# A change to a kernel

A Trainium2 kernel in Tile. Each change is traced through the code before it is run; then its result is given, and at the end why.

## The inputs

From the reference program:

~~~python
kernel_name = 'mk_cond_resid_d1_seqx_r2_c37050'
_drawn_inputs = setup_inputs
def setup_inputs(seed: int=0):
    np.random.seed(seed)
    _w = jnp.asarray
    def _rec_inputs():
        import jax
        import jax.numpy as jnp
        _rk = jax.random.key(seed)
        x = 7.22e-05 + 1 * jax.random.normal(jax.random.fold_in(_rk, 1), (8, 512, 1024), jnp.float32)
        _lenS = 512 - jax.random.randint(jax.random.fold_in(_rk, 7), (8,), 0, max(1, 512 // 4) + 1, jnp.int32)
        _lenS2 = 512 - jax.random.randint(jax.random.fold_in(_rk, 8), (8,), 0, max(1, 512 // 4) + 1, jnp.int32)
        cond_2048 = jax.random.bernoulli(jax.random.fold_in(_rk, 11), 0.5063, (8, 1024)).astype(jnp.float32)
        return (x, cond_2048)
    x, cond_2048 = _rec_inputs()
    def _L0_cond_setup():
        import jax, jax.numpy as jnp
        import numpy as np
        NH = 8
        NEG = -1e+30
        key = jax.random.key(seed)
        k1, k2, k3, k4 = jax.random.split(key, 4)
        B, D, T = (4, 512, 1024)
        x = jax.random.normal(k1, (B, D, T), dtype=jnp.float32)
        mask = jax.random.randint(k2, (B, T), 0, 2).astype(jnp.float32)
        lim = float(np.sqrt(6.0 / (D + D)))
        Wq = jax.random.uniform(k3, (D, D), dtype=jnp.float32, minval=-lim, maxval=lim)
        Wo = jax.random.uniform(k4, (D, D), dtype=jnp.float32, minval=-lim, maxval=lim)
        return {'x': x, 'mask': mask, 'Wq': Wq, 'Wo': Wo}
    _L0_cond_all = _L0_cond_setup()
    _L0_cond_in = {k: v for k, v in _L0_cond_all.items() if k in ('Wq', 'Wo')}
    del _L0_cond_all
    return {'x': x, 'cond_2048': cond_2048, 'L0_cond_Wq': _L0_cond_in['Wq'], 'L0_cond_Wo': _L0_cond_in['Wo']}
def setup_inputs(seed=0):
    import zlib
    import numpy as np
    out = dict(_drawn_inputs(seed))
    spreads = {}
    factors = {}
    for name, (base, spread) in spreads.items():
        noise = np.random.default_rng([zlib.crc32(name.encode()), seed]).standard_normal(out[name].shape)
        drawn = base * np.exp(spread * noise) if base else spread * noise
        out[name] = jnp.asarray(drawn.astype(out[name].dtype))
    for name, factor in factors.items():
        out[name] = (out[name] * factor).astype(out[name].dtype)
    return out
~~~

## The kernel

This version passes the check below. Parts that the changes do not touch are left out, as marked.

~~~python
import math
from collections import deque
from contextlib import ExitStack
import concourse.bass as bass
import concourse.tile as tile
from concourse import mybir
from concourse.masks import make_identity
from concourse._compat import with_exitstack
F32 = mybir.dt.float32
I32 = mybir.dt.int32
AF = mybir.ActivationFunctionType
ALU = mybir.AluOpType
AX = mybir.AxisListType
PSUM = bass.MemoryType.PSUM
DRAM = bass.MemoryType.DRAM
NH = 8
NEG = -1e30
# ... lines 18 to 23 stand in the diff
    B, D, T = x.shape
    P = 128
    DK = D // NH
    SCALE = 1.0 / math.sqrt(DK)
    ND = D // P
    NT = T // P
    NB = 512
    NN = T // NB
    G = NB // P
    A = P // Q
    sb = ctx.enter_context(tc.tile_pool(name="gsb", bufs=2))
    ps = ctx.enter_context(tc.tile_pool(name="gps", bufs=2, space=PSUM))
    dr = ctx.enter_context(tc.tile_pool(name="gdr", bufs=2, space=DRAM))
    def bank(name):
        return ps.tile([P, NB], F32, tag="t", name=name, bufs=4)
    xs, cqs, ncs, npens = {}, {}, {}, {}
    def load_batch(b):
        xs[b] = []
        for c in range(ND):
            xt = sb.tile([P, T], F32, tag="x", name=f"x_{b}_{c}", bufs=ND)
            nc.sync.dma_start(xt, x[b, c * P : (c + 1) * P, :])
            xs[b].append(xt)
    def load_mask(b):
        cq = sb.tile([P, NT], F32, tag="cq", name=f"cq_{b}")
        with nc.allow_non_contiguous_dma(reason="a column of the mask"):
            nc.sync.dma_start(cq, mask[b].rearrange("(t p) -> p t", p=P))
        n = sb.tile([P, NB], F32, tag="nc", name=f"nc_{b}")
        for r in range(2):
            nc.sync.dma_start(
                n[r * DK : (r + 1) * DK, :],
                mask[b, r * NB : (r + 1) * NB].partition_broadcast(DK),
            )
        nc.gpsimd.tensor_scalar(n, n, -SCALE, None, ALU.mult)
        npen = sb.tile([P, T], F32, tag="npen", name=f"npen_{b}")
        nc.sync.dma_start(npen, mask[b].partition_broadcast(P))
        nc.gpsimd.tensor_scalar(npen, npen, -1.0, NEG, ALU.add, ALU.mult)
        cqs[b], ncs[b], npens[b] = cq, n, npen
    q2s, k2s, v4s = {}, {}, {}
    def prep_tasks(b, pr):
        nm = f"{b}_{pr}"
        qT = sb.tile([P, T], F32, tag="qT", name=f"qT_{nm}", bufs=1)
        def project(n):
            cols = slice(n * NB, (n + 1) * NB)
            pq = bank(f"pq_{nm}_{n}")
            for dc in range(ND):
                nc.tensor.matmul(
                    pq,
                    wqT[:, dc, pr * P : (pr + 1) * P],
                    xs[b][dc][:, cols],
                    start=(dc == 0),
                    stop=(dc == ND - 1),
                )
            nc.scalar.copy(qT[:, cols], pq)
            if n < NN - 1:
                return
            for h in range(2):
                rows = slice(h * DK, (h + 1) * DK)
                q2 = sb.tile([P, T], F32, tag="q2", name=f"q2_{nm}_{h}", bufs=3)
                nc.sync.dma_start(q2[0:DK, :], qT[rows, :])
                nc.sync.dma_start(q2[DK:P, 0:NB], qT[rows, NB:T])
                nc.sync.dma_start(q2[DK:P, NB:T], qT[rows, 0:NB])
                k2 = sb.tile([P, NB], F32, tag="k2", name=f"k2_{nm}_{h}", bufs=3)
                nc.gpsimd.tensor_tensor(k2, q2[:, 0:NB], ncs[b], ALU.mult)
                q2s[b, pr, h], k2s[b, pr, h] = q2, k2
        def values():
            v = sb.tile([P, T], F32, tag="v", name=f"v_{nm}", bufs=1)
            nc.vector.transpose(
                v.rearrange("p (j b) -> p b j", j=Q), qT.rearrange("p (b j) -> p b j", j=Q)
            )
            vds[b, pr] = dr.tile([P, T], F32, tag="vd", name=f"vd_{nm}", bufs=3)
            nc.sync.dma_start(vds[b, pr], v)
        return [lambda n=n: project(n) for n in range(NN)] + [values]
    vds = {}
    def spread(b, pr, h):
        if (b, pr) not in vds:
            return
        v4 = sb.tile([P, DK, T // Q], F32, tag="v4", name=f"v4_{b}_{pr}_{h}", bufs=2)
        for a in range(A):
            nc.sync.dma_start(
                v4[a * Q : (a + 1) * Q, :, :].rearrange("i (d j) b -> i d (j b)", d=2),
                vds[b, pr][h * DK : (h + 1) * DK, :].rearrange("(d i) n -> i d n", i=Q),
            )
        v4s[b, pr, h] = v4
    es, rs, sums, ris, tes, rbs, cTs, avs = {}, {}, {}, {}, {}, {}, {}, {}
    def scores(u):
        b, pr, h, c = u
        nm = "%d_%d_%d_%d" % u
        q2, k2 = q2s[b, pr, h], k2s[b, pr, h]
        s = ps.tile([P, T], F32, tag="s", name=f"s_{nm}")
        for r in range(2):
            at = (c * P + r * NB) % T
            nc.tensor.matmul(
                s[:, r * NB : (r + 1) * NB],
                q2[r * DK : (r + 1) * DK, at : at + P],
                k2[r * DK : (r + 1) * DK, :],
                start=True,
                stop=True,
            )
        if c == 0:
            sums[b, pr, h] = sb.tile([P, NT], F32, tag="sum", name=f"sum_{nm}")
            rs[b, pr, h] = sb.tile([P, T // Q, NT, Q], F32, tag="r", name=f"r_{nm}")
        e = sb.tile([P, T], F32, tag="e", name=f"e_{nm}", bufs=3)
        least = sb.tile([P, 1], F32, tag="least", name=f"least_{nm}", bufs=4)
        nc.vector.tensor_tensor_reduce(
            e, s, npens[b], cqs[b][:, c : c + 1], BIG, ALU.add, ALU.min, least
        )
        nc.scalar.activation(
            e, e, AF.Exp, bias=least, scale=-1.0, accum_out=sums[b, pr, h][:, c : c + 1]
        )
        es[u] = e
    def turn(u):
        b, pr, h, c = u
        nc.vector.transpose(
            rs[b, pr, h][:, :, c, :], es.pop(u).rearrange("p (b j) -> p b j", j=Q)
        )
    def invert(head):
        ris[head] = sb.tile([P, NT], F32, tag="ri", name="ri_%d_%d_%d" % head)
        nc.vector.reciprocal(ris[head], sums.pop(head))
    def shares(head):
        b, pr, h = head
        nm = "%d_%d_%d" % head
        ri = ris.pop(head)
        pt = bank(f"pr_{nm}")
# ... lines 147 to 151 left out
        if h == 0:
            rbs[b, pr] = sb.tile([P, T], F32, tag="rb", name=f"rb_{nm}", bufs=1)
# ... lines 154 to 157 left out
    def attend(head, part):
        b, pr, h = head
        nm = "%d_%d_%d" % head
        v4, r = v4s[head], rs[head]
        if part == 0:
            avs[head] = [bank(f"av_{nm}_{a}") for a in range(A)]
        av = avs[head]
# ... lines 165 to 175 left out
        if part == 0:
            return
        rows = slice(h * DK, (h + 1) * DK)
        if h == 0:
            tes[b, pr] = [
                sb.tile([P, NT, A, Q], F32, tag=f"te{m}", name=f"te{m}_{nm}", bufs=1)
                for m in range(2)
            ]
            cTs[b, pr] = [
                sb.tile([P, NB], F32, tag="cT", name=f"cT_{nm}_{n}", bufs=10) for n in range(NN)
            ]
        te = tes[b, pr]
        for a in range(A):
            for m in range(2):
                nc.scalar.copy(
                    te[m][rows, :, a, :],
                    av[a][m * DK : (m + 1) * DK, 0 : NT * Q].rearrange("p (c j) -> p c j", j=Q),
                )
        del avs[head], rs[head]
        flat = [te[m].rearrange("p c a j -> p (c a j)") for m in range(2)]
        for n in range(NN):
            cols = slice(n * NB, (n + 1) * NB)
            nc.gpsimd.tensor_tensor(
                flat[0][rows, cols], flat[0][rows, cols], flat[1][rows, cols], ALU.add
            )
            nc.gpsimd.tensor_tensor(
                cTs[b, pr][n][rows, :], flat[0][rows, cols], rbs[b, pr][rows, cols], ALU.mult
            )
        if h == 1 and pr == ND - 1:
            outs.extend(lambda ec=ec, n=n: output(b, ec, n) for n in range(NN) for ec in range(ND))
    def output(b, ec, n):
        nm = f"{b}_{ec}_{n}"
        cols = slice(n * NB, (n + 1) * NB)
        xr = sb.tile([P, NB], F32, tag="xr", name=f"xr_{nm}")
        nc.sync.dma_start(xr, x[b, ec * P : (ec + 1) * P, cols])
        po = bank(f"po_{nm}")
        for dc in range(ND):
            nc.tensor.matmul(
                po,
                woT[:, dc, ec * P : (ec + 1) * P],
                cTs[b, dc][n],
                start=(dc == 0),
                stop=(dc == ND - 1),
            )
        o = sb.tile([P, NB], F32, tag="o", name=f"o_{nm}")
        nc.scalar.copy(o, po)
        nc.gpsimd.tensor_tensor(o, o, xr, ALU.add)
        nc.gpsimd.dma_start(out[b, ec * P : (ec + 1) * P, cols], o)
    order = [(b, pr) for b in range(B) for pr in range(ND)]
    heads = [(b, pr, h) for b, pr in order for h in range(2)]
    preps, outs = deque(), deque()
    with tc.manual_schedule():
        load_batch(0)
        load_mask(0)
        for task in prep_tasks(*order[0]):
            task()
        for h in range(2):
            spread(*order[0], h)
        last = None
        for i in range(len(heads) + 1):
            head = heads[i] if i < len(heads) else None
            before = heads[i - 1] if i else None
            if head:
                b, pr, h = head
                if h == 0:
                    nxt = order.index((b, pr)) + 1
                    if nxt < len(order):
                        preps.extend(prep_tasks(*order[nxt]))
                elif pr == ND - 2 and b + 1 < B:
                    load_batch(b + 1)
                    load_mask(b + 1)
            for s in range(NT // 2):
                for c in (2 * s, 2 * s + 1):
                    if head:
                        scores((*head, c))
                    if last:
                        turn(last)
                        if last[3] == NT - 1:
                            invert(last[:3])
                    last = (*head, c) if head else None
                if s in (1, 2) and before:
                    attend(before, s - 1)
                    if s == 2 and order.index(before[:2]) + 1 < len(order):
                        spread(*order[order.index(before[:2]) + 1], before[2])
                if s in (0, 3):
                    if preps:
                        preps.popleft()()
                    if outs and not (head and head[2] == 0):
                        outs.popleft()()
                if s == 0 and before:
                    shares(before)
# ... lines 267 to 273 stand in the diff
    DK = D // NH
    SCALE = 1.0 / math.sqrt(DK)
    ND = D // P
    NT = T // P
    NB = 512
    NN = T // NB
# ... lines 280 to 306 stand in the diff
            for d in range(ND):
# ... lines 308 to 325 stand in the diff
            out_offset=bass.IndirectOffsetOnAxis(ap=place[:, b, i : i + 1], axis=0),
            in_=xt,
            in_offset=None,
        )
        if i % G == G - 1:
            for d in range(ND):
# ... lines 332 to 343 stand in the diff
                pt[:, d * n : (d + 1) * n], xin[:n, d * P : (d + 1) * P], ident[:n, :n]
            )
# ... lines 346 to 361 stand in the diff
            nc.tensor.matmul(
                pq[:, :KH],
                wqT[:, d, pr * P : (pr + 1) * P],
                xcs[b][:, d, cols],
                start=(d == 0),
# ... lines 367 to 437 stand in the diff
        for a in range(A):
            nc.sync.dma_start(
                row[:, :, a, :].rearrange("h c j -> (h c) j"), rt[a * Q : a * Q + 2 * NC, :]
            )
        rb = sb.tile([P, W], F32, tag="rb", name=f"rb_{b}_{pr}")
        for h in range(2):
            nc.sync.dma_start(
                rb[h * DK : (h + 1) * DK, :],
# ... lines 446 to 481 stand in the diff
            ods[b] = dr.tile([NK, D], F32, tag="od", name=f"od_{b}")
        po = bank(f"po_{b}_{i}")
        for pr in range(ND):
            nc.tensor.matmul(
                po[:n, :],
                cTs[b, pr][:, i * P : i * P + n],
                woT[:, pr, :],
                start=(pr == 0),
                stop=(pr == ND - 1),
# ... lines 491 to 580 stand in the diff
    tc: tile.TileContext,
    x: bass.AP,
    mask: bass.AP,
    wq: bass.AP,
    wo: bass.AP,
    out: bass.AP,
):
    nc = tc.nc
    B, D, T = x.shape
    P = 128
    ND = D // P
    NT = T // P
    NB = 512
    const = ctx.enter_context(tc.tile_pool(name="const", bufs=1))
    ident = const.tile([P, P], F32, name="ident")
    make_identity(nc, ident)
    wqT = const.tile([P, ND, D], F32, name="wqT")
    woT = const.tile([P, ND, D], F32, name="woT")
    kept = const.tile([P, B], F32, name="kept")
# ... lines 600 to 605 stand in the diff
        m = sb.tile([P, B, NT], F32, name="m")
        with nc.allow_non_contiguous_dma(reason="the mask by tokens"):
            nc.sync.dma_start(m, mask.rearrange("b (c p) -> p b c", p=P))
        for w, wT, nm in ((wq, wqT, "wq"), (wo, woT, "wo")):
            wn = sb.tile([P, ND, D], F32, name=f"{nm}_n")
            nc.sync.dma_start(wn, w.rearrange("(c p) d -> p c d", p=P))
            for d in range(ND):
                pt = ps.tile([P, NB], F32, tag="t", name=f"{nm}_t{d}")
                for e in range(ND):
                    nc.tensor.transpose(
                        pt[:, e * P : (e + 1) * P], wn[:, e, d * P : (d + 1) * P], ident
                    )
                nc.scalar.copy(wT[:, d, :], pt)
        ones = sb.tile([P, P], F32, name="ones")
        nc.gpsimd.memset(ones, 1.0)
        earlier = sb.tile([P, P], F32, name="earlier")
        nc.gpsimd.affine_select(
            earlier,
            ones,
            pattern=[[1, P]],
            compare_op=ALU.is_gt,
            fill=0.0,
            base=0,
            channel_multiplier=-1,
        )
        token = sb.tile([P, NT], F32, name="token")
        nc.gpsimd.iota(
            token,
            pattern=[[P, NT]],
            base=0,
            channel_multiplier=1,
            allow_small_or_imprecise_dtypes=True,
        )
        cols = m.rearrange("p b c -> p (b c)")
        odd = sb.tile([P, B * NT], F32, name="odd")
        nc.vector.tensor_tensor(odd, cols, cols, ALU.mult)
        nc.vector.tensor_tensor(odd, odd, cols, ALU.not_equal)
        counts = ps.tile([P, 3, B, NT], F32, tag="n", name="counts", bufs=1)
        for i, (left, right) in enumerate(((earlier, cols), (ones, cols), (ones, odd))):
# ... lines 645 to 647 left out
        pos = sb.tile([P, B, NT], F32, name="pos")
        nc.vector.tensor_copy(pos, counts[:, 0, :, :])
        nc.vector.memset(kept, 0.0)
        for c in range(NT):
            nc.vector.tensor_tensor(pos[:, :, c], pos[:, :, c], kept, ALU.add)
            nc.vector.tensor_tensor(kept, kept, counts[:, 1, :, c], ALU.add)
        behind = sb.tile([P, B, NT], F32, name="behind")
        at = sb.tile([P, B, NT], F32, name="at")
        for b in range(B):
            nc.vector.tensor_tensor(behind[:, b, :], token, pos[:, b, :], ALU.subtract)
            nc.vector.tensor_scalar(
                behind[:, b, :], behind[:, b, :], kept[:, b : b + 1], None, ALU.add
            )
        nc.vector.tensor_tensor(at, pos, behind, ALU.subtract)
        nc.vector.tensor_tensor(at, at, m, ALU.mult)
        nc.vector.tensor_tensor(at, at, behind, ALU.add)
        nc.vector.tensor_copy(place, at)
        nc.vector.tensor_scalar(at, pos, float(1 - NK), None, ALU.add)
        nc.vector.tensor_tensor(at, at, m, ALU.mult)
        nc.vector.tensor_scalar(at, at, float(NK - 1), None, ALU.add)
        nc.vector.tensor_copy(origin, at)
        most = sb.tile([P, 2], F32, name="most")
        nc.vector.tensor_reduce(most[:, 0:1], kept, axis=AX.X, op=ALU.max)
        nc.vector.tensor_reduce(
            most[:, 1:2], counts[:, 2, :, :].rearrange("p b c -> p (b c)"), axis=AX.X, op=ALU.add
        )
        nc.vector.tensor_scalar(most[:, 1:2], most[:, 1:2], float(T), None, ALU.mult)
# ... lines 675 to 684 stand in the diff
def kernel(**inputs):
    import numpy as _np
    import concourse.bacc as _bacc
    import concourse.tile as _tile
    from concourse import mybir as _mybir
    from concourse.bass_utils import run_bass_kernel_spmd as _run
    nc = _bacc.Bacc("TRN2", target_bir_lowering=False, num_devices=1)
    arrays, args = {}, []
    for name in _INS:
        a = _np.ascontiguousarray(inputs[name])
        arrays[f"in_{name}_dram"] = a
        args.append(nc.dram_tensor(f"in_{name}_dram", a.shape, _mybir.dt.from_np(a.dtype), kind="ExternalInput").ap())
    for i, (shape, dtype) in enumerate(_OUTS):
        dt = _mybir.dt.from_np(_np.dtype(dtype))
        args.append(nc.dram_tensor(f"out_{i}_dram", shape, dt, kind="ExternalOutput").ap())
    with _tile.TileContext(nc) as tc:
        kernel_body(tc, *args)
    r = _run(nc, [arrays], core_ids=[0])
    got = tuple(r.results[0][f"out_{i}_dram"] for i in range(len(_OUTS)))
    return got[0]
~~~

## The check

Each version is built for the chip and then run in the instruction-level simulator with its race detector on. The run must end, and the outputs must be finite and agree with the reference within bounds. A version can fail by a data race, a semaphore race, a deadlock, NaN or inf, wrong values, a read of memory that it has not written, or a refusal by the build. The simulator fills memory that was never written with NaN and refuses most reads of bytes that still belong to an earlier tile. Tile gives a tile its slot at its first write; tiles of one tag take their slots in the order in which the code first writes them, while other ready work may be reordered; a deadlock over slots is found when the kernel is built. The race detector takes semaphore waits and drains, with what follows from them, as order. Queue order serves between TensorE's matmuls and transposes, except in the row-tile case below; on another engine it does not order a compute instruction's write after an earlier compute instruction's read, whatever the distance. It also counts as data races, when nothing orders them, two engines on one PSUM bank and 32-partition quadrant, reads included; two matmuls from different row tiles of one tiling mode into one bank and quadrant; and two Pool instructions in which different Q7 cores both read or both write the same 16 partitions, the cores being counted from each operand's start partition. A wait on an engine's compute instruction covers its earlier compute instructions. Most reads of SBUF or PSUM bytes last written under another tensor's name are refused, padding included.

## Change 1, to the kernel above

~~~diff
--- before.py
+++ after.py
@@ -18,6 +18,7 @@
 BIG = 3.0e38
 Q = 32
 NK = 576
+TINY = 1e-26
 @with_exitstack
 def attention_of_all_tokens(ctx, tc, x, mask, out, ident, wqT, woT):
     nc = tc.nc
@@ -267,7 +268,7 @@
         while outs:
             outs.popleft()()
 @with_exitstack
-def attention_of_kept_tokens(ctx, tc, x, out, ident, wqT, woT, kept, place, origin):
+def attention_of_kept_tokens(ctx, tc, x, out, ident, wqT, woT, kept, place, origin, flag):
     nc = tc.nc
     B, D, T = x.shape
     P = 128
@@ -280,27 +281,46 @@
     G = NB // P
     A = P // Q
     KH = NK // 2
-    KB = NK // Q
     sizes = [min(P, NK - c * P) for c in range(-(-NK // P))]
     NC = len(sizes)
+    LAST = NC - 1
+    assert sizes[LAST] == DK == P // 2
     W = NC * P
     sb = ctx.enter_context(tc.tile_pool(name="fsb", bufs=2))
-    ps = ctx.enter_context(tc.tile_pool(name="fps", bufs=1, space=PSUM))
+    ps = ctx.enter_context(tc.tile_pool(name="fps", bufs=2, space=PSUM))
     dr = ctx.enter_context(tc.tile_pool(name="fdr", bufs=2, space=DRAM))
     keep = ctx.enter_context(tc.tile_pool(name="keep", bufs=1))
     count = keep.tile([P, NK], F32, name="count")
     nc.gpsimd.iota(
         count, pattern=[[1, NK]], base=0, channel_multiplier=0, allow_small_or_imprecise_dtypes=True
     )
+    key = keep.tile([P, NC], F32, name="key")
+    nc.gpsimd.iota(
+        key, pattern=[[P, NC]], base=0, channel_multiplier=1, allow_small_or_imprecise_dtypes=True
+    )
+    nc.vector.tensor_scalar(key[DK:P, LAST:NC], key[DK:P, LAST:NC], float(-DK), None, ALU.add)
+    pads = keep.tile([P, B, NC], F32, name="pads")
+    for b in range(B):
+        nc.vector.tensor_scalar(pads[:, b, :], key, kept[:, b : b + 1], None, ALU.is_ge)
+    pens = keep.tile([P, B, NC], F32, name="pens")
+    nc.vector.tensor_scalar(pens, pads, NEG, None, ALU.mult)
+    halves = keep.tile([P, P], F32, name="halves")
+    for r in range(2):
+        rows = slice(r * DK, (r + 1) * DK)
+        for k in range(2):
+            nc.vector.tensor_copy(halves[rows, k * DK : (k + 1) * DK], ident[rows, rows])
+    nscale = keep.tile([1, P], F32, name="nscale")
+    nc.vector.memset(nscale, -SCALE)
+    low = keep.tile([P, 2, NC], F32, name="low")
+    nc.vector.memset(low, 1.0)
     sums, ris = [], []
     for i in range(2):
         sums.append(keep.tile([P, 2, NC], F32, name=f"sums_{i}"))
         ris.append(keep.tile([P, Q], F32, name=f"ris_{i}"))
-        nc.gpsimd.memset(sums[i], 1.0)
         nc.gpsimd.memset(ris[i], 1.0)
     def bank(name):
-        return ps.tile([P, NB], F32, tag="t", name=name, bufs=4)
-    xs, xbars, xds, xcs, npens = {}, {}, {}, {}, {}
+        return ps.tile([P, NB], F32, tag="t", name=name)
+    xs, xbars, xds, xins, xcs, valids = {}, {}, {}, {}, {}, {}
     def load_batch(b):
         xs[b] = {}
         for r in range(NN):
@@ -308,18 +328,23 @@
                 t = sb.tile([P, NB], F32, tag="x", name=f"x_{b}_{d}_{r}", bufs=NN * ND)
                 nc.sync.dma_start(t, x[b, d * P : (d + 1) * P, r * NB : (r + 1) * NB])
                 xs[b][d, r] = t
-        xbars[b] = sb.tile([P, ND, NN], F32, tag="xbar", name=f"xbar_{b}")
-        npens[b] = sb.tile([P, NK], F32, tag="npen", name=f"npen_{b}")
-        nc.gpsimd.tensor_scalar(
-            npens[b], count, kept[:, b : b + 1], NEG / SCALE, ALU.is_ge, ALU.mult
-        )
-        xds[b] = dr.tile([T, D], F32, tag="xd", name=f"xd_{b}")
+    def queries_of(b):
+        valid = sb.tile([P, NK], F32, tag="valid", name=f"valid_{b}")
+        nc.gpsimd.tensor_scalar(valid, count, kept[:, b : b + 1], None, ALU.is_lt)
+        part = sb.tile([P, KH], F32, tag="part", name=f"part_{b}")
+        for r in range(2):
+            rows = slice(r * DK, (r + 1) * DK)
+            nc.gpsimd.tensor_copy(part[rows, :], valid[rows, r * KH : (r + 1) * KH])
+        valids[b] = valid, part
     def sort(b, i):
         r, at = divmod(i * P, NB)
         pt = bank(f"xt_{b}_{i}")
         for d in range(ND):
             nc.tensor.transpose(pt[:, d * P : (d + 1) * P], xs[b][d, r][:, at : at + P], ident)
-        xt = sb.tile([P, D], F32, tag="xt", name=f"xt_{b}_{i}")
+        if i == 0:
+            xds[b] = dr.tile([T, D], F32, tag="xd", name=f"xd_{b}")
+            xbars[b] = sb.tile([P, ND, NN], F32, tag="xbar", name=f"xbar_{b}")
+        xt = sb.tile([P, D], F32, tag="xt", name=f"xt_{b}_{i}", bufs=4)
         nc.scalar.copy(xt, pt)
         nc.gpsimd.indirect_dma_start(
             out=xds[b],
@@ -332,12 +357,17 @@
                 nc.vector.tensor_reduce(
                     xbars[b][:, d, r : r + 1], xs[b][d, r], axis=AX.X, op=ALU.add
                 )
+    def load_rows(b):
+        xins[b] = []
+        for i, n in enumerate(sizes):
+            xin = sb.tile([P, D], F32, tag="xin", name=f"xin_{b}_{i}", bufs=NC)
+            nc.sync.dma_start(xin[:n, :], xds[b][i * P : i * P + n, :])
+            xins[b].append(xin)
     def collect(b, i):
         n = sizes[i]
         if i == 0:
-            xcs[b] = sb.tile([P, ND, NK], F32, tag="xc", name=f"xc_{b}")
-        xin = sb.tile([P, D], F32, tag="xin", name=f"xin_{b}_{i}", bufs=3)
-        nc.sync.dma_start(xin[:n, :], xds[b][i * P : i * P + n, :])
+            xcs[b] = sb.tile([P, ND, NK], F32, tag="xc", name=f"xc_{b}", bufs=1)
+        xin = xins[b][i]
         pt = bank(f"xc_{b}_{i}")
         for d in range(ND):
             nc.tensor.transpose(
@@ -346,16 +376,17 @@
         nc.scalar.copy(
             xcs[b][:, :, i * P : i * P + n], pt[:, : ND * n].rearrange("p (d n) -> p d n", d=ND)
         )
-        if i == NC - 1:
+        if i == LAST:
             mean = sb.tile([P, ND], F32, tag="mean", name=f"mean_{b}")
             nc.vector.tensor_tensor(mean, xbars[b][:, :, 0], xbars[b][:, :, 1], ALU.add)
             nc.vector.tensor_scalar(xcs[b][:, :, NK - 1], mean, 1.0 / T, None, ALU.mult)
-    qTs, v4s = {}, {}
-    def project(b, pr, hf):
+    qTs, vs, tops, biases = {}, {}, {}, {}
+    def project(pair, hf):
+        b, pr = pair
         nm = f"{b}_{pr}"
         if hf == 0:
-            qTs[b, pr] = sb.tile([P, NK], F32, tag="qT", name=f"qT_{nm}", bufs=3)
-        qT = qTs[b, pr]
+            qTs[pair] = sb.tile([P, W], F32, tag="qT", name=f"qT_{nm}", bufs=4)
+        qT = qTs[pair]
         cols = slice(hf * KH, (hf + 1) * KH)
         pq = bank(f"pq_{nm}_{hf}")
         for d in range(ND):
@@ -367,71 +398,123 @@
                 stop=(d == ND - 1),
             )
         nc.scalar.copy(qT[:, cols], pq[:, :KH])
-        if hf == 0:
-            return
-        v = sb.tile([P, NK], F32, tag="v", name=f"v_{nm}", bufs=1)
-        nc.vector.transpose(
-            v.rearrange("p (j k) -> p k j", j=Q), qT.rearrange("p (k j) -> p k j", j=Q)
-        )
-        vd = dr.tile([P, NK], F32, tag="vd", name=f"vd_{nm}")
-        nc.sync.dma_start(vd, v)
-        v4 = sb.tile([P, 2, DK, KB], F32, tag="v4", name=f"v4_{nm}")
-        for a in range(A):
-            nc.sync.dma_start(
-                v4[a * Q : (a + 1) * Q, :, :, :].rearrange("i h (g j) k -> i (h g) (j k)", j=Q),
-                vd.rearrange("(g i) n -> i g n", i=Q),
-            )
-        v4s[b, pr] = v4
-    es, rs, rbs, cTs = {}, {}, {}, {}
+        if hf == 1:
+            nc.gpsimd.tensor_copy(qT[:, NK:W], qT[:, NK - DK : NK])
+    def values(pair):
+        nm = "%d_%d" % pair
+        qT = qTs[pair]
+        v = sb.tile([P, NC, P], F32, tag="v", name=f"v_{nm}", bufs=4)
+        for at, n in ((0, LAST), (LAST, 1)):
+            pt = bank(f"v_{nm}_{at}")
+            for i in range(n):
+                c = at + i
+                nc.tensor.transpose(
+                    pt[:, i * P : (i + 1) * P], qT[:, c * P : (c + 1) * P], ident
+                )
+            nc.vector.tensor_copy(
+                v[:, at : at + n, :], pt[:, : n * P].rearrange("p (c d) -> p c d", d=P)
+            )
+        vs[pair] = v
+        sq = sb.tile([P, NC, P], F32, tag="sq", name=f"sq_{nm}", bufs=1)
+        nc.gpsimd.tensor_tensor(sq, v, v, ALU.mult)
+        lengths = sb.tile([P, 2 * NC], F32, tag="len", name=f"len_{nm}")
+        nc.vector.tensor_reduce(
+            lengths,
+            sq.rearrange("p c (h d) -> p (c h) d", h=2),
+            axis=AX.X,
+            op=ALU.add,
+        )
+        tops[pair] = sb.tile([P, 1], F32, tag="top", name=f"top_{nm}")
+        nc.vector.tensor_reduce(tops[pair], lengths, axis=AX.X, op=ALU.max)
+    def longest(pair):
+        nm = "%d_%d" % pair
+        pt = bank(f"top_{nm}")
+        nc.tensor.transpose(pt[:1, :P], tops[pair], ident)
+        tops[pair] = sb.tile([1, 1], F32, tag="top1", name=f"top1_{nm}")
+        nc.vector.tensor_reduce(tops[pair], pt[:1, :P], axis=AX.X, op=ALU.max)
+    def bias_of(pair):
+        b, pr = pair
+        pt = bank(f"bias_{b}_{pr}")
+        nc.tensor.matmul(pt[:, 0:1], nscale, tops.pop(pair), start=True, stop=True)
+        m = sb.tile([P, 1], F32, tag="m", name=f"m_{b}_{pr}")
+        nc.vector.tensor_copy(m, pt[:, 0:1])
+        biases[pair] = sb.tile([P, NC], F32, tag="bias", name=f"bias_{b}_{pr}")
+        nc.vector.tensor_scalar(biases[pair], pens[:, b, :], m, None, ALU.add)
+    es, avs, rbs, cTs = {}, {}, {}, {}
     def scores(pair, c):
+        qT, nm = qTs[pair], "%d_%d_%d" % (*pair, c)
+        heads = [slice(h * DK, (h + 1) * DK) for h in range(2)]
+        keys = slice(c * P, c * P + sizes[c])
+        if c < LAST:
+            e = sb.tile([P, 2, 2, KH], F32, tag="e", name=f"e_{nm}", bufs=6)
+        else:
+            e = sb.tile([P, 1, 2, KH], F32, tag="el", name=f"el_{nm}")
+            s = ps.tile([P, 2, NB], F32, tag="s", name=f"s_{nm}")
+        for hf in range(2):
+            queries = slice(hf * KH, (hf + 1) * KH)
+            to = slice(0, P)
+            if c < LAST:
+                s = ps.tile([P, 2, NB], F32, tag="s", name=f"s_{nm}_{hf}")
+            else:
+                to = slice(hf * DK, (hf + 1) * DK)
+            for h in range(2):
+                nc.tensor.matmul(
+                    s[to, h, :KH], qT[heads[h], keys], qT[heads[h], queries], start=True, stop=True
+                )
+            if c < LAST or hf == 1:
+                nc.scalar.activation(
+                    e[:, hf if c < LAST else 0, :, :],
+                    s[:, :, :KH],
+                    AF.Exp,
+                    bias=biases[pair][:, c : c + 1],
+                    scale=SCALE,
+                )
+        es[pair, c] = e
+    def add_up(pair, c):
         b, pr = pair
-        qT, n = qTs[pair], sizes[c]
-        nm = f"{b}_{pr}_{c}"
-        s = [ps.tile([P, 2, NB], F32, tag=f"s{h}", name=f"s{h}_{nm}") for h in range(2)]
-        for hf in range(2):
-            for h in range(2):
-                rows = slice(h * DK, (h + 1) * DK)
-                nc.tensor.matmul(
-                    s[h][:n, hf, :KH],
-                    qT[rows, c * P : c * P + n],
-                    qT[rows, hf * KH : (hf + 1) * KH],
-                    start=True,
-                    stop=True,
-                )
-        if c == 0:
-            rs[pair] = sb.tile([P, 2, KB, NC, Q], F32, tag="r", name=f"r_{nm}")
-        acc = sums[pr % 2]
+        valid, part = valids[b]
+        e = es[pair, c]
         for h in range(2):
-            e = sb.tile([P, NK], F32, tag="e", name=f"e{h}_{nm}", bufs=5)
-            least = sb.tile([P, 1], F32, tag="least", name=f"least{h}_{nm}", bufs=6)
+            junk = sb.tile([P, NK], F32, tag="junk", name=f"junk_{b}_{pr}_{c}_{h}", bufs=1)
+            n = NK if c < LAST else KH
             nc.vector.tensor_tensor_reduce(
-                e[:n, :].rearrange("p (f k) -> p f k", f=2),
-                s[h][:n, :, :KH],
-                npens[b][:n, :].rearrange("p (f k) -> p f k", f=2),
-                -SCALE,
-                BIG,
+                junk[:, :n].rearrange("p (f k) -> p f k", k=KH),
+                e[:, :, h, :],
+                (valid if c < LAST else part).rearrange("p (f k) -> p f k", k=KH),
+                1.0,
+                0.0,
+                ALU.mult,
                 ALU.add,
-                ALU.min,
-                least[:n, :],
-            )
-            nc.scalar.activation(
-                e[:n, :],
-                e[:n, :],
-                AF.Exp,
-                bias=least[:n, :],
-                scale=-1.0,
-                accum_out=acc[:n, h, c : c + 1],
-            )
-            es[pair, c, h] = e
-    def turn(pair, c, h):
-        n = sizes[c]
-        nc.vector.transpose(
-            rs[pair][:n, h, :, c, :], es.pop((pair, c, h))[:n, :].rearrange("p (k j) -> p k j", j=Q)
-        )
+                sums[pr % 2][:, h, c : c + 1],
+            )
+    def attend(pair):
+        nm = "%d_%d" % pair
+        v = vs.pop(pair)
+        av = ps.tile([P, 2, NB], F32, tag="av", name=f"av_{nm}", bufs=1)
+        for c in range(NC):
+            e = es[pair, c]
+            for hf in range(2):
+                for h in range(2):
+                    head = slice(h * DK, (h + 1) * DK)
+                    keys = slice(0, P) if c < LAST else slice(hf * DK, (hf + 1) * DK)
+                    nc.tensor.matmul(
+                        av[head, hf, :KH],
+                        v[keys, c, head],
+                        e[keys, hf if c < LAST else 0, h, :],
+                        start=(c == 0),
+                        stop=(c == LAST),
+                    )
+        avs[pair] = av
     def invert(pair):
         b, pr = pair
-        ri = ris[pr % 2]
-        nc.vector.reciprocal(ri[:, : 2 * NC], sums[pr % 2].rearrange("p h c -> p (h c)"))
+        acc, ri = sums[pr % 2], ris[pr % 2]
+        pt = bank(f"half_{b}_{pr}")
+        nc.tensor.matmul(pt[:, 0:2], halves, acc[:, :, LAST], start=True, stop=True)
+        nc.vector.tensor_copy(acc[:, :, LAST], pt[:, 0:2])
+        for h in range(2):
+            nc.vector.tensor_tensor(acc[:, h, :], acc[:, h, :], pads[:, b, :], ALU.add)
+        nc.vector.tensor_tensor(low, low, acc, ALU.min)
+        nc.vector.reciprocal(ri[:, : 2 * NC], acc.rearrange("p h c -> p (h c)"))
         rt = sb.tile([P, Q], F32, tag="rt", name=f"rt_{b}_{pr}")
         nc.vector.transpose(rt, ri)
         row = dr.tile([2, NC, A, Q], F32, tag="row", name=f"row_{b}_{pr}")
@@ -446,36 +529,19 @@
                 row[h].rearrange("c a j -> (c a j)").partition_broadcast(DK),
             )
         rbs[pair] = rb
-    def attend(pair):
-        b, pr = pair
-        v4, r = v4s.pop(pair), rs.pop(pair)
-        av = [bank(f"av_{b}_{pr}_{a}") for a in range(A)]
-        chunks = [sum(n > a * Q for n in sizes) for a in range(A)]
-        for k in range(KB):
-            for h in range(2):
-                for a in range(A):
-                    quad = slice(a * Q, (a + 1) * Q)
-                    nc.tensor.matmul(
-                        av[a][h * DK : (h + 1) * DK, : chunks[a] * Q],
-                        v4[quad, h, :, k],
-                        r[quad, h, k, : chunks[a], :].rearrange("p c j -> p (c j)"),
-                        start=(k == 0),
-                        stop=(k == KB - 1),
-                    )
-        cT = sb.tile([P, W], F32, tag="cT", name=f"cT_{b}_{pr}", bufs=ND + 3)
-        rb4 = rbs.pop(pair).rearrange("p (c a j) -> p c a j", a=A, j=Q)
-        cT4 = cT.rearrange("p (c a j) -> p c a j", a=A, j=Q)
-        for a in range(A):
-            m = chunks[a]
-            nc.vector.tensor_tensor(
-                cT4[:, :m, a, :],
-                av[a][:, : m * Q].rearrange("p (c j) -> p c j", j=Q),
-                rb4[:, :m, a, :],
-                ALU.mult,
-            )
+    def contexts(pair):
+        cT = sb.tile([P, NK], F32, tag="cT", name="cT_%d_%d" % pair, bufs=ND + 3)
+        av, rb = avs.pop(pair), rbs.pop(pair)
+        nc.vector.tensor_tensor(
+            cT.rearrange("p (f k) -> p f k", f=2),
+            av[:, :, :KH],
+            rb[:, :NK].rearrange("p (f k) -> p f k", f=2),
+            ALU.mult,
+        )
         nc.vector.tensor_copy(cT[:, NK - 1 : NK], qTs.pop(pair)[:, NK - 1 : NK])
         cTs[pair] = cT
-    ods, gs = {}, {}
+    ods, gs, xrs = {}, {}, {}
+    stores = [[], []]
     def output(b, i):
         n = sizes[i]
         if i == 0:
@@ -491,90 +557,148 @@
             )
         oc = sb.tile([P, D], F32, tag="oc", name=f"oc_{b}_{i}")
         nc.scalar.copy(oc[:n, :], po[:n, :])
-        nc.sync.dma_start(ods[b][i * P : i * P + n, :], oc[:n, :])
-        if i == NC - 1:
-            gs[b] = {}
-    def fetch(b, i):
-        g = sb.tile([P, D], F32, tag="g", name=f"g_{b}_{i}", bufs=6)
-        nc.gpsimd.indirect_dma_start(
-            out=g,
-            out_offset=None,
-            in_=ods[b],
-            in_offset=bass.IndirectOffsetOnAxis(ap=origin[:, b, i : i + 1], axis=0),
-        )
-        gs[b][i] = g
+        stores[0].append(
+            lambda: nc.sync.dma_start(ods[b][i * P : i * P + n, :], oc[:n, :])
+        )
+    def load_rest(b):
+        for r in range(NN):
+            for d in range(ND):
+                xr = sb.tile([P, NB], F32, tag="xr", name=f"xr_{b}_{r}_{d}", bufs=NN * ND)
+                nc.sync.dma_start(xr, x[b, d * P : (d + 1) * P, r * NB : (r + 1) * NB])
+                xrs[b, r, d] = xr
+    def fetch(b):
+        for i in range(NT):
+            g = sb.tile([P, D], F32, tag="g", name=f"g_{b}_{i}", bufs=6)
+            nc.gpsimd.indirect_dma_start(
+                out=g,
+                out_offset=None,
+                in_=ods[b],
+                in_offset=bass.IndirectOffsetOnAxis(ap=origin[:, b, i : i + 1], axis=0),
+            )
+            gs[b, i] = g
     def finish(b, r, d):
-        if d == 0:
-            for i in range(r * G, (r + 1) * G):
-                fetch(b, i)
-        xr = sb.tile([P, NB], F32, tag="xr", name=f"xr_{b}_{r}_{d}", bufs=3)
-        cols = slice(r * NB, (r + 1) * NB)
-        nc.sync.dma_start(xr, x[b, d * P : (d + 1) * P, cols])
+        xr = xrs.pop((b, r, d))
         pt = bank(f"o_{b}_{r}_{d}")
         for i in range(G):
             nc.tensor.transpose(
-                pt[:, i * P : (i + 1) * P], gs[b][r * G + i][:, d * P : (d + 1) * P], ident
+                pt[:, i * P : (i + 1) * P], gs[b, r * G + i][:, d * P : (d + 1) * P], ident
             )
         nc.vector.tensor_tensor(xr, pt, xr, ALU.add)
-        nc.sync.dma_start(out[b, d * P : (d + 1) * P, cols], xr)
+        stores[0].append(
+            lambda: nc.sync.dma_start(out[b, d * P : (d + 1) * P, r * NB : (r + 1) * NB], xr)
+        )
+    def issue_stores():
+        for store in stores[1]:
+            store()
+        stores[1] = stores[0]
+        stores[0] = []
     pairs = [(b, pr) for b in range(B) for pr in range(ND)]
-    def tasks_of(b, pr):
-        todo = []
-        if pr < ND - 1:
-            todo += [(1.9, lambda hf=hf: project(b, pr + 1, hf)) for hf in range(2)]
-        elif b + 1 < B:
-            todo += [(1.9, lambda hf=hf: project(b + 1, 0, hf)) for hf in range(2)]
-        if pr < 2 and b + 1 < B:
-            half = range(pr * NT // 2, (pr + 1) * NT // 2)
-            todo += [(0.5, lambda i=i: sort(b + 1, i)) for i in half]
-        if b > 0 and pr < 3:
-            mine = {0: (0, 1), 1: (2, 3), 2: (4,)}[pr]
-            todo += [(3.4, lambda i=i: output(b - 1, i)) for i in mine]
-        if pr == 2 and b + 1 < B:
-            todo += [(0.5, lambda i=i: collect(b + 1, i)) for i in range(NC)]
-        if pr == ND - 1 and b > 0:
-            todo += [(0.5, lambda r=r, d=d: finish(b - 1, r, d)) for r in range(NN) for d in range(ND)]
+    def tasks_of(p):
+        b, pr = pairs[p]
+        front, back, end = [], [], []
+        if p + 2 < len(pairs):
+            ahead = pairs[p + 2]
+            front = [(2.0, lambda hf=hf: project(ahead, hf)) for hf in range(2)]
+            front.append((0.6, lambda: values(ahead)))
+        if b + 1 < B:
+            if pr < 2:
+                mine = range(0, 5) if pr == 0 else range(5, NT)
+                back += [(0.5, lambda i=i: sort(b + 1, i)) for i in mine]
+            if pr == 2:
+                front = [(0.5, lambda i=i: collect(b + 1, i)) for i in range(NC)] + front
+        if b > 0:
+            if pr < 3:
+                mine = {0: (0, 1), 1: (2, 3), 2: (4,)}[pr]
+                (back if pr else end).extend((3.6, lambda i=i: output(b - 1, i)) for i in mine)
+            else:
+                back += [(0.5, lambda r=r, d=d: finish(b - 1, r, d)) for r in range(NN) for d in range(ND)]
+        return mix(front, back) + end
+    def mix(front, back):
+        todo, t = [], [0.0, 0.0]
+        lists = [deque(front), deque(back)]
+        total = [max(0.1, sum(c for c, _ in x)) for x in lists]
+        while lists[0] or lists[1]:
+            k = 0 if lists[0] and (not lists[1] or t[0] / total[0] <= t[1] / total[1]) else 1
+            cost, task = lists[k].popleft()
+            t[k] += cost
+            todo.append((cost, task))
         return todo
     with tc.manual_schedule():
         load_batch(0)
+        queries_of(0)
         for i in range(NT):
             sort(0, i)
+        load_rows(0)
+        load_batch(1)
         for i in range(NC):
             collect(0, i)
-        for hf in range(2):
-            project(0, 0, hf)
-        waiting = []
-        for p in range(len(pairs) + 1):
-            pair = pairs[p] if p < len(pairs) else None
+        for pair in pairs[:2]:
+            for hf in range(2):
+                project(pair, hf)
+            values(pair)
+            longest(pair)
+            bias_of(pair)
+        for p, pair in enumerate(pairs):
+            b, pr = pair
             before = pairs[p - 1] if p else None
-            todo = []
-            if pair:
-                if pair[1] == 0 and pair[0] + 1 < B:
-                    load_batch(pair[0] + 1)
-                todo = tasks_of(*pair)
-            share = sum(t for t, _ in todo) / (NC - 1)
+            todo = tasks_of(p)
+            share = sum(t for t, _ in todo) / NC
             done = 0.0
             for c in range(NC):
-                if pair:
-                    scores(pair, c)
-                for late in waiting:
-                    turn(*late)
-                waiting = [(pair, c, h) for h in range(2)] if pair else []
-                if before and c == 0:
+                scores(pair, c)
+                if c:
+                    add_up(pair, c - 1)
+                if c == 0 and before:
+                    add_up(before, LAST)
                     invert(before)
-                if before and c == 1:
-                    attend(before)
-                if c != 1:
-                    limit = share * (c if c else 1)
-                    while todo and (done < limit - 0.3 or c == NC - 1):
-                        cost, task = todo.pop(0)
-                        task()
-                        done += cost
+                if c == 2 and before:
+                    contexts(before)
+                if 0 < p < len(pairs) - 1:
+                    if c == 0:
+                        longest(pairs[p + 1])
+                    if c == 1:
+                        bias_of(pairs[p + 1])
+                if pr == 0 and c == 1 and b + 1 < B:
+                    queries_of(b + 1)
+                if pr == 1 and c == 4 and b + 1 < B:
+                    load_rows(b + 1)
+                    if b + 2 < B:
+                        load_batch(b + 2)
+                if pr == 2 and c == 3 and b > 0:
+                    load_rest(b - 1)
+                if pr == 3 and c == 0 and b > 0:
+                    fetch(b - 1)
+                while todo and (done < share * (c + 1) - 0.3 or c == LAST):
+                    cost, task = todo.pop(0)
+                    task()
+                    done += cost
+                issue_stores()
+            attend(pair)
+        last = pairs[-1]
+        load_rest(B - 1)
+        add_up(last, LAST)
+        invert(last)
+        worst = sb.tile([P, 1], F32, tag="worst", name="worst")
+        nc.vector.tensor_reduce(worst, low.rearrange("p h c -> p (h c)"), axis=AX.X, op=ALU.min)
+        pt = bank("worst_t")
+        nc.tensor.transpose(pt[:1, :P], worst, ident)
+        one = sb.tile([1, 1], F32, tag="one", name="one")
+        nc.vector.tensor_reduce(one, pt[:1, :P], axis=AX.X, op=ALU.min)
+        nc.vector.tensor_scalar(one, one, TINY, None, ALU.is_lt)
+        nc.vector.tensor_copy(flag, one)
+        contexts(last)
         for i in range(NC):
             output(B - 1, i)
+            issue_stores()
+        issue_stores()
+        issue_stores()
+        fetch(B - 1)
         for r in range(NN):
             for d in range(ND):
                 finish(B - 1, r, d)
+                issue_stores()
+        issue_stores()
+        issue_stores()
 @with_exitstack
 def kernel_body(
     ctx: ExitStack,
@@ -600,6 +724,7 @@
     place = const.tile([P, B, NT], I32, name="place")
     origin = const.tile([P, B, NT], I32, name="origin")
     verdict = const.tile([P, 1], I32, name="verdict")
+    flag = const.tile([1, 1], I32, name="flag")
     with tc.tile_pool(name="start", bufs=1) as sb, tc.tile_pool(
         name="pstart", bufs=2, space=PSUM
     ) as ps:
@@ -675,10 +800,12 @@
         nc.vector.tensor_tensor(most[:, 0:1], most[:, 0:1], most[:, 1:2], ALU.add)
         nc.vector.tensor_scalar(most[:, 0:1], most[:, 0:1], float(2 * T), None, ALU.min)
         nc.vector.tensor_copy(verdict, most[:, 0:1])
+    nc.vector.memset(flag, 1)
     choice = nc.values_load(verdict[0:1, 0:1], min_val=0, max_val=2 * T)
-    with tc.If(choice < NK) as few:
-        attention_of_kept_tokens(tc, x, out, ident, wqT, woT, kept, place, origin)
-    with few.Else():
+    with tc.If(choice < NK):
+        attention_of_kept_tokens(tc, x, out, ident, wqT, woT, kept, place, origin, flag)
+    again = nc.values_load(flag[0:1, 0:1], min_val=0, max_val=1)
+    with tc.If(again > 0):
         attention_of_all_tokens(tc, x, mask, out, ident, wqT, woT)
 _INS = ['x', 'cond_2048', 'L0_cond_Wq', 'L0_cond_Wo']
 _OUTS = [((8, 512, 1024), 'float32')]
~~~

### Trace

1. Hunks in order.
 - `TINY` is added, and `flag` is passed in.
 - Setup: PSUM pool `fps` goes to `bufs=2`; new keep tiles are `key`, `pads`, `pens`, `halves`, `nscale`, `low`.
 - `load_batch` shrinks; `queries_of` makes `valid` and `part`.
 - `sort` now creates `xds[b]` and `xbars[b]`, and `xt` gets 4 slots.
 - `load_rows` (tag `xin`, 5 slots) is split from `collect`; `xc` has 1 slot.
 - `project` makes qT 640 wide; `values`, `longest` and `bias_of` are new.
 - `scores`, `add_up`, `attend`, `invert` and `contexts` are rewritten (tags `s`, `av`, `e`, `el`, `junk`).
 - Stores are deferred through `stores`; `load_rest`, `fetch` and `finish` are split.
 - `tasks_of`, `mix` and the main loop are rewritten.
 - `kernel_body` gets `flag` and a second `If`.

2. PSUM space. `t` takes 1 bank x 2, `s` [P,2,512] takes 2 banks x 2, and `av` takes 2 banks x 1: 2+4+2 = 8. This fits exactly.

3. SBUF space. The larger tags in bytes are x 16384, valid 4608, part 2304, xt 8192, xin 10240, xc 9216, qT 10240, v 10240, sq 2560, e 27648, el 4608, junk 2304, rb 5120, cT 16128, oc 4096, xr 16384, g 12288. They sum to 162560. Constants, `keep` and small tags add about 22 KiB. The Trainium skill's SBUF page gives about 208 KiB usable, so this closes.

4. Do row tiles meet in one bank? In `scores`, `s[to, h, :KH]` takes `qT[heads[h], keys]`: row tile 0 goes to bank 0 and row tile 64 to bank 1, for the last chunk as well. In `attend`, the last chunk uses `keys = slice(hf * DK, ...)` into `av[head, hf, :KH]`, so row tile hf keeps to bank hf. The heads use different quadrants, so the `start=(c == 0)` of one head does not clear the other's bits. Closed.

5. Are the padded columns of qT written before `values` transposes columns 512:640? `nc.gpsimd.tensor_copy(qT[:, NK:W], qT[:, NK - DK : NK])` fills 576:640 from 512:576 after half 1. `v[64:128, LAST]` therefore repeats the last 64 keys, matching `el`, whose upper half holds query half 1. Closed.

6. Are `sums` written although the memset is gone? `add_up` writes each column c on all 128 partitions, the last through `part`. `invert` adds the two halves with the `halves` matmul. `pads` adds 1 where a key is masked, so the reciprocal there is finite. Closed.

7. Slots of `e`: 6 slots, 4 tiles per pair. Pair p+1 takes two free slots and then those of pair p, whose last reads are `add_up` and `attend(pair)` at the end of p. `av` has one slot and `contexts(before)` at c=2 reads it before the next `attend`. qT of p-2 is popped during p-1, before `project(p+2)` at p. `cT` for (b-1,3) is made at c=2 of (b,0). With b between 1 and 6 the outputs come after 7.1 of cost, against a c=1 limit of 5.42, so they start at c=2 after `contexts`. Closed.

8. Deferred stores: is output 4 of b-1 stored before `fetch(b-1)` at pr=3, c=0? A store queued at trip c is issued at the end of trip c+1. At pr=2 `mix` puts `output(b-1, 4)` second, or first at b=7 where front is empty, so it runs in an early trip. Closed.

9. `load_rows(b + 1)` runs at `pr == 1 and c == 4`, ahead of the `while todo` loop of that trip. Are all eight sorts of b+1 issued by then? pr=0 issues sorts 0 to 4; pr=1 has 5, 6, 7 in `back`.
 Take b=0, p=1. Front is project 2.0, project 2.0, values 0.6, total 4.6. Back is three sorts of 0.5, total 1.5, since `if b > 0` adds no outputs. Share is 6.1/5 = 1.22.
 `mix`: at 0<=0 a project goes out (0.435); then sort 5 (0.333); 0.435 <= 0.333 fails, so sort 6 (0.667); then project (0.870); then sort 7 (1.0); then values. The order is P, S5, S6, P, S7, V.

10. The loop for p=1, with limit `share * (c + 1) - 0.3`:
 - c=0: limit 0.92; P, done 2.0.
 - c=1: limit 2.14; S5, done 2.5.
 - c=2: limit 3.36; S6, done 3.0; P, done 5.0.
 - c=3: limit 4.58; 5.0 is not below it, nothing runs.
 - c=4: `load_rows(b + 1)` is traced first, then `load_batch(b + 2)`. Only then does the limit, now 5.8, let S7 and V out.
 So `load_rows(1)` precedes `sort(1, 7)` in the code.

11. Does Tile restore the order? It takes dependencies from the code's order: the read of `xds[1]` waits for sorts 0 to 6, and the scatter of sort 7 waits for that read. The read stays early on every schedule.

12. Which bytes are missing? Kept tokens of block 7 go to rows just below `kept[1]`; dropped ones go from row `kept[1]` on in token order. With about 518 kept, roughly rows 453 to 517 belong to block 7. `load_rows` reads rows 0 to 575, so it covers them. Rows 518 to 575 hold early dropped tokens and are written. Nothing was written to `xd_1` before batch 1's sorts. The read takes in never-written DRAM (NaN fill).

13. Is the fault confined to b=0? For b=1 the back total is 1.5+7.2 = 8.7, so three sorts reach only 0.172 against 0.435 and all run right after the first project. Only batch 1's rows are hit, which is enough.

14. Does `load_batch(2)` before sort 7 deadlock? The `x_2_*_1` loads need slots that sort (1,7) still reads. That sort's transposes, copy, scatter and reductions need only work ahead of those loads: bank `t`, `xt`, and `load_rows(1)`, which is earlier on the sync queue. No cycle follows, provided the other engines can go on while these loads wait.

15. Is the branch taken? `choice < NK` needs the largest kept count below 576 and a 0/1 mask. The mean is 518 with deviation 16, so this is likely.

16. Ranking. The early `load_rows(1)` is certain on every schedule in the kept branch: rows never written are read. A build refusal over the x slots is possible but has no cycle. NaN is another sign of the same read. The forecast is a read of unwritten memory.

Verdict before the run: it reads memory that it has not written, or goes out of bounds (chance of passing: 5 in 100).

### Result

The version deadlocked.

~~~text
DeadlockException: Deadlock detected!
Tile xr_7_1_2_7106 (needed by I-7107, InstDMACopy from kernel.py::567) is waiting for a slot of tag 'xr' of pool 'fsb' (bufs=8); all of that tag's slots are held by xr_6_1_2_6868, xr_6_1_3_6870, xr_7_0_0_7094, xr_7_0_1_7096, xr_7_0_2_7098, xr_7_0_3_7100, xr_7_1_0_7102, xr_7_1_1_7104.
If the tiles on a line above must be live at the same time, raise bufs= for their tag or give some of them another tag.
  line 827, in kernel: with _tile.TileContext(nc) as tc:
~~~

## Trying a fix

The message says that the load of `xr_7_1_2` finds all 8 `xr` slots held: six by batch 7, two by `xr_6_1_2` and `xr_6_1_3`. Those two are finished in the last trip. Its `issue_stores()` only moves their stores into `stores[1]`, and the next call follows `load_rest(B - 1)`. The load therefore waits for stores behind it on the sync queue. The added deferral sets this off; the tail needs one `issue_stores()` before that load, which costs no slot. `load_rows(b + 1)` has the same slip of order before `sort(1, 7)`, found in steps 9 to 12; it must follow the tasks. Separately, the Pool copy of `part[64:128]` uses cores 0 to 3 where full-height instructions use 4 to 7, perhaps with nothing ordering the next one; VectorE can copy it.

~~~diff
--- before.py
+++ after.py
@@ -335,5 +335,5 @@
         for r in range(2):
             rows = slice(r * DK, (r + 1) * DK)
-            nc.gpsimd.tensor_copy(part[rows, :], valid[rows, r * KH : (r + 1) * KH])
+            nc.vector.tensor_copy(part[rows, :], valid[rows, r * KH : (r + 1) * KH])
         valids[b] = valid, part
     def sort(b, i):
@@ -661,8 +661,4 @@
                 if pr == 0 and c == 1 and b + 1 < B:
                     queries_of(b + 1)
-                if pr == 1 and c == 4 and b + 1 < B:
-                    load_rows(b + 1)
-                    if b + 2 < B:
-                        load_batch(b + 2)
                 if pr == 2 and c == 3 and b > 0:
                     load_rest(b - 1)
@@ -674,6 +670,11 @@
                     done += cost
                 issue_stores()
+                if pr == 1 and c == LAST and b + 1 < B:
+                    load_rows(b + 1)
+                    if b + 2 < B:
+                        load_batch(b + 2)
             attend(pair)
         last = pairs[-1]
+        issue_stores()
         load_rest(B - 1)
         add_up(last, LAST)
~~~

Both held tiles get their stores ahead of the last loads, so the slots come free. All eight sorts now precede `load_rows`, and the drained task list precedes `load_batch(b + 2)`, whose slots then wait only on earlier work. No tile or byte of space is added. The remaining risk is a race or wrong value that the build failure hid, since the new score and flag code has not run yet; this keeps the chance below certainty. Chance of passing: 72 in 100.

The patched version passed the check.

The run confirms that the build now orders everything and that all checks pass; the patched version was not run on a chip. It cures the deadlock. The `load_rows` and `part` hunks were not tested alone. That `part` has "nothing ordering the next one" is unproven: no message names that copy, and its move to VectorE may be unneeded. The patch gives up issuing `load_rows` and `load_batch(b + 2)` ahead of the last trip's tasks.

## Why change 1 failed

The deciding rule, from the code and the message: under `manual_schedule` a load must not wait for a slot whose release stands behind it on its own queue. In the earlier kernel `finish` issued its load and its store together, so no later load of the tag could be queued between them. For `load_rows` the rule is that a read gets only the writes that the code places before it.

On a chip. The build stops while the instructions are being ordered, so no program exists and nothing reaches a chip.

The trace in hindsight. No step followed tag `xr`; step 3 only counted its bytes. Step 8 tested deferred stores against `fetch` alone, and step 14 sought a cycle only for the `x` slots. Step 8's sentence that a store queued at trip c is issued at the end of trip c+1 is false for the last trip of p = 31: no trip follows it, and the next call stands after `load_rest(B - 1)`. The assumption was that every deferred `out` store is issued before `load_rest` reuses its slot. Running p = 31 and `issue_stores` by hand, then reading on past the loop to `load_rest(B - 1)`, would have shown two stores pending against eight new tiles.

Steps 9 to 13 recount correctly. That second fault stands in the failing version, but its effect was not run, because the build stops first. The patched version lacks it: the call now follows the task loop of the last trip at `pr == 1`.

Step 16 ranked wrongly. Both orders are fixed by the code, and a build deadlock is met before any simulated read.

To carry over. When a change under `manual_schedule` defers stores in a list and loads tiles of the same tag on the same queue, run the code to each place where such loads are issued, past the loop's last trip as well, and count the stores still in the list there; loads beyond the free slots wait for stores queued behind them.
